# Down-projection passes: scheduling of the residual-tile prefetch around the output slots

A Trainium2 kernel in raw Bass for eight cores, reviewed for correctness before it was run.

## The reference

~~~python
import numpy as np
import jax
import jax.numpy as jnp
def _softmax(x, axis=-1):
    return jax.nn.softmax(x, axis=axis)
def _gelu(x):
    return jax.nn.gelu(x, approximate=True)
def _silu(x):
    return jax.nn.silu(x)
def _sigmoid(x):
    return jax.nn.sigmoid(x)
def _layernorm(x, axis=-1, eps=1e-5):
    m = jnp.mean(x, axis=axis, keepdims=True)
    v = jnp.var(x, axis=axis, keepdims=True)
    return (x - m) / jnp.sqrt(v + eps)
def _scatter_add(tgt, idx, src, axis=0):
    return tgt.at[idx].add(src)
def _segment_sum(src, seg, n):
    return jax.ops.segment_sum(src, seg, n)
kernel_name = 'mk_seq_preln_d1_jaxref_2048_65b3bd'
def setup_inputs(seed: int = 0):
    np.random.seed(seed)
    _w = jnp.asarray
    def _L0_attn_setup():
        import jax, jax.numpy as jnp
        import numpy as np
        BATCH, SEQ, D_MODEL, D_STATE = (4, 4096, 2048, 1024)
        key = jax.random.key(seed)
        kx, kb, kc = jax.random.split(key, 3)
        x = jax.random.normal(kx, (BATCH, SEQ, D_MODEL), dtype=jnp.float32)
        B = jax.random.normal(kb, (D_STATE, D_MODEL), dtype=jnp.float32) * 0.01
        C = jax.random.normal(kc, (D_MODEL, D_STATE), dtype=jnp.float32) * 0.01
        D = jnp.zeros((D_MODEL,), dtype=jnp.float32)
        return {'x': x, 'B': B, 'C': C, 'D': D}
    _L0_attn_in = _L0_attn_setup()
    def _L0_ffn_setup():
        import jax, jax.numpy as jnp
        import numpy as np
        DIM = 2048
        HID = 5632
        ZERO_POINT = 128.0
        def _qlinear(x, wq, scale):
            W = (wq.astype(jnp.float32) - ZERO_POINT) * scale[:, None]
            return jnp.einsum('bsd,hd->bsh', x, W)
        key = jax.random.key(seed)
        ks = jax.random.split(key, 7)
        B, S = (4, 2048)
        sg = jax.random.uniform(ks[1], (HID,)) * (0.02 / np.sqrt(DIM)) + 0.0001
        su = jax.random.uniform(ks[3], (HID,)) * (0.02 / np.sqrt(DIM)) + 0.0001
        sd = jax.random.uniform(ks[5], (DIM,)) * (0.02 / np.sqrt(HID)) + 0.0001
        return {'x': jax.random.normal(ks[0], (B, S, DIM), dtype=jnp.float32), 'wq_gate': jax.random.randint(ks[2], (HID, DIM), 0, 256, dtype=jnp.int32), 's_gate': sg, 'wq_up': jax.random.randint(ks[4], (HID, DIM), 0, 256, dtype=jnp.int32), 's_up': su, 'wq_down': jax.random.randint(ks[6], (DIM, HID), 0, 256, dtype=jnp.int32), 's_down': sd}
    _L0_ffn_in = _L0_ffn_setup()
    _d = {
        "L0_attn_x": _L0_attn_in["x"],
        "L0_attn_B": _L0_attn_in["B"],
        "L0_attn_C": _L0_attn_in["C"],
        "L0_attn_D": _L0_attn_in["D"],
        "L0_ffn_wq_gate": _L0_ffn_in["wq_gate"],
        "L0_ffn_s_gate": _L0_ffn_in["s_gate"],
        "L0_ffn_wq_up": _L0_ffn_in["wq_up"],
        "L0_ffn_s_up": _L0_ffn_in["s_up"],
        "L0_ffn_wq_down": _L0_ffn_in["wq_down"],
        "L0_ffn_s_down": _L0_ffn_in["s_down"],
    }
    _x0 = _d["L0_attn_x"]
    _d["L0_attn_x"] = jax.random.normal(jax.random.fold_in(jax.random.key(seed), 1), (16, 2048, 2048), dtype=_x0.dtype)
    del _x0
    return _d
def reference(L0_attn_x, L0_attn_B, L0_attn_C, L0_attn_D, L0_ffn_wq_gate, L0_ffn_s_gate, L0_ffn_wq_up, L0_ffn_s_up, L0_ffn_wq_down, L0_ffn_s_down):
    def _L0_attn_ref(x, B, C, D):
        import jax, jax.numpy as jnp
        import numpy as np
        BATCH, SEQ, D_MODEL, D_STATE = (4, 4096, 2048, 1024)
        state = jnp.tanh(jnp.einsum('bsd,nd->bsn', x, B))
        return jnp.einsum('bsn,dn->bsd', state, C) + D * x
    def _L0_ffn_ref(x, wq_gate, s_gate, wq_up, s_up, wq_down, s_down):
        import jax, jax.numpy as jnp
        import numpy as np
        DIM = 2048
        HID = 5632
        ZERO_POINT = 128.0
        def _qlinear(x, wq, scale):
            W = (wq.astype(jnp.float32) - ZERO_POINT) * scale[:, None]
            return jnp.einsum('bsd,hd->bsh', x, W)
        gate = _qlinear(x, wq_gate, s_gate)
        gate = jax.nn.silu(gate)
        up = _qlinear(x, wq_up, s_up)
        return _qlinear(gate * up, wq_down, s_down)
    x = L0_attn_x
    x = x + _L0_attn_ref(_layernorm(x, axis=-1), L0_attn_B, L0_attn_C, L0_attn_D)
    x = x + _L0_ffn_ref(_layernorm(x, axis=-1), L0_ffn_wq_gate, L0_ffn_s_gate, L0_ffn_wq_up, L0_ffn_s_up, L0_ffn_wq_down, L0_ffn_s_down)
    return x
~~~

## The kernel before

This version failed with a data race:

~~~text
RaceCondition: Single-core race (core 0)
WRITE(X1S4) without proper synchronization with prior op READ(X1S4) that updates L_OUTP4 to 48, but this WRITE only waited on L_OUTP4 >= 32. The prior op is SDMA packets on SWDGE queue 0 (qPoolDynamic) engines 0,1,2,3,4,5,6,7,8,9,10,11,12,13,14,15 (#258 on engine 0).
Prior Instruction I-12338 :  PL DMACopy out=[dt.float32@out_set+2098688:[[2048, 128], [1, 512]]] in=[dt.float32@X1S4_set:[[512, 128], [1, 512]]] queue=qPoolDynamic mode=Copy oob_is_err=True cce_op=AluOpType.bypass single_packet=False ant_dge_precooked=False  update:S[L_OUTP4]+=16
Current Instruction I-12365 :  PL TensorTensor out=[dt.float32@X1S4_set:[[512, 128], [1, 512]]] in=[dt.float32@X1S6_set:[[512, 128], [1, 512]], dt.float32@X1S4_set:[[512, 128], [1, 512]]] op=AluOpType.add  update:S[POOL_DONE]++1
~~~

Parts that the change does not touch are left out, as marked.

~~~python
import numpy as np
import concourse.bass as bass
import concourse.mybir as mybir
from concourse.bass_utils import run_bass_kernel_spmd
from contextlib import ExitStack
F32 = mybir.dt.float32
BF16 = mybir.dt.bfloat16
FP16 = mybir.dt.float16
I32 = mybir.dt.int32
AF = mybir.ActivationFunctionType
ALU = mybir.AluOpType
NCORE = 8
TOK = 4096
D = 2048
NST = 1024
HID = 5632
DC = D // 128
NCH = NST // 128
HC = HID // 128
SL = 4
NBLK = TOK // 512
NT = TOK // 128
PT = 1024
NPASS = TOK // PT
GT = PT // 128
NSET = HC
NDT = SL * 11
NX = 10
NRING = 6
NLQ = 4
NXS = 6
NX1 = 8
NTMP = 2
EPS = 1e-5
# ... lines 35 to 38 left out
class Stream:
# ... lines 40 to 44 left out
    def wait(self, *tokens):
        for t in tokens:
# ... lines 47 to 54 left out
            self.passed[sem.name] = value
            self.ops.append(lambda e, s=sem, v=value: e.wait_ge(s, v))
    def do(self, fn, *tokens, mark=True):
        self.wait(*tokens)
        if not mark:
            self.ops.append(fn)
            return None
        self.n += 1
        self.ops.append(lambda e, f=fn: f(e).then_inc(self.sem, 1))
        return (self.sem, self.n)
    def dma(self, lane, fn, *tokens):
        self.wait(*tokens)
        lane.n += 16
        self.ops.append(lambda e, f=fn: f(e).then_inc(lane.sem, 16))
        return (lane.sem, lane.n)
    def run(self, engine):
        for op in self.ops:
            op(engine)
def build_nc():
    nc = bass.Bass("TRN2", target_bir_lowering=False)
    xin = nc.dram_tensor("xin", [TOK, D], F32, kind="ExternalInput").ap()
    wgi = nc.dram_tensor("wgi", [HC, 128, D], I32, kind="ExternalInput").ap()
    wui = nc.dram_tensor("wui", [HC, 128, D], I32, kind="ExternalInput").ap()
    wdi = nc.dram_tensor("wdi", [SL * 11, 128, D], I32, kind="ExternalInput").ap()
    bmi = nc.dram_tensor("bmi", [NCH, 128, D], F32, kind="ExternalInput").ap()
    cmi = nc.dram_tensor("cmi", [SL, 2, 128, D], F32, kind="ExternalInput").ap()
    sgc = nc.dram_tensor("sgc", [128, HC], F32, kind="ExternalInput").ap()
    suc = nc.dram_tensor("suc", [128, HC], F32, kind="ExternalInput").ap()
    sdb = nc.dram_tensor("sdb", [SL, 128, 512], F32, kind="ExternalInput").ap()
    dbc = nc.dram_tensor("dbc", [128, D], F32, kind="ExternalInput").ap()
    ident = nc.dram_tensor("ident", [128, 128], FP16, kind="ExternalInput").ap()
    out = nc.dram_tensor("out", [TOK, D], F32, kind="ExternalOutput").ap()
    gu_img = nc.dram_tensor("gu_img", [NSET, 128, 4, 1024], FP16, kind="Internal").ap()
    d_img = nc.dram_tensor("d_img", [SL * 11, 128, D], BF16, kind="Internal").ap()
    ds_img = nc.dram_tensor("ds_img", [2, 7, 128, HC // 2, 512], BF16, kind="Internal").ap()
    x1_d = nc.dram_tensor("x1_d", [TOK, D], F32, kind="Internal").ap()
    h2_d = nc.dram_tensor("h2_d", [TOK, D], FP16, kind="Internal").ap()
    with ExitStack() as ctx:
        E = ctx.enter_context
        SGC = E(nc.sbuf_tensor("SGC", [128, HC], F32))
        SUC = E(nc.sbuf_tensor("SUC", [128, HC], F32))
        IDENT = E(nc.sbuf_tensor("IDENT", [128, 128], FP16))
        NEGH = E(nc.sbuf_tensor("NEGH", [128, 1], F32))
        NEGZ = E(nc.sbuf_tensor("NEGZ", [128, 1], F32))
        VART = E(nc.sbuf_tensor("VART", [128, 12], F32))
        RSTDT = E(nc.sbuf_tensor("RSTDT", [128, 12], F32))
        NMRT = E(nc.sbuf_tensor("NMRT", [128, 12], F32))
        NMT = E(nc.sbuf_tensor("NMT", [128, 12], F32))
        BNS = E(nc.sbuf_tensor("BNS", [128, 6, 4, 6], F32))
        BNA = E(nc.sbuf_tensor("BNA", [128, 6, 2], F32))
        with ExitStack() as actx:
            A = actx.enter_context
            WB = A(nc.sbuf_tensor("WB", [128, NCH, DC, 128], BF16))
            WC = A(nc.sbuf_tensor("WC", [128, SL, NCH, 512], BF16))
            SFM = A(nc.sbuf_tensor("SFM", [128, NCH, 512], BF16))
            HTM = [A(nc.sbuf_tensor(f"HTM{i}", [128, D], FP16)) for i in range(4)]
            TD = [A(nc.sbuf_tensor(f"TD{i}", [128, 512], F32)) for i in range(2)]
            DBC = A(nc.sbuf_tensor("DBC", [128, D], F32))
            H2T = [A(nc.sbuf_tensor(f"H2T{i}", [128, D], FP16)) for i in range(2)]
            XT = [None] * NX
            for i in (8, 9, 0, 1, 2, 3, 4, 5, 6, 7):
                XT[i] = A(nc.sbuf_tensor(f"XT{i}", [128, D], F32))
            HFM1 = A(nc.sbuf_tensor("HFM1", [128, DC, 512], FP16))
            TDV = A(nc.sbuf_tensor("TDV", [128, 512], F32))
        with ExitStack() as sctx:
            BST = [sctx.enter_context(nc.sbuf_tensor(f"BSTP{i}", [128, 8 * 1024], F32))
                   for i in range(1)]
            BST = [sctx.enter_context(nc.sbuf_tensor(f"BST{i}", [128, D], F32))
                   for i in range(4)]
        with ExitStack() as rctx:
            RING, SDT = [], []
            for i in range(2):
                RING += [rctx.enter_context(nc.sbuf_tensor(f"RING{i}_{j}", [128, D], BF16))
                         for j in range(3)]
                SDT.append(rctx.enter_context(nc.sbuf_tensor(f"SDT{i}", [128, 512], F32)))
        SETW = [E(nc.sbuf_tensor(f"SETW{i}", [128, 7, 1024], FP16)) for i in range(2)]
        TP = [None] * 8
        def tp_over(i, j):
            with ExitStack() as tctx:
                for k in range(i, j):
                    TP[k] = tctx.enter_context(nc.sbuf_tensor(f"TP{k}", [128, 512], F32))
        tp_over(0, 2)
        LQA = E(nc.sbuf_tensor("LQA", [128, 1024], I32))
        GFM = [E(nc.sbuf_tensor("GFM0", [128, HC // 2, PT], BF16))]
        with ExitStack() as xctx:
            X1S = [xctx.enter_context(nc.sbuf_tensor(f"X1S{i}", [128, 512], F32))
                   for i in range(NX1)]
        with ExitStack() as xctx:
            JW = [xctx.enter_context(nc.sbuf_tensor(f"JW{i}", [128, 4, 512], BF16))
                  for i in range(2)]
            JS = [xctx.enter_context(nc.sbuf_tensor(f"JS{i}", [128, 2, 512], BF16))
                  for i in range(4)]
        with ExitStack() as xctx:
            xctx.enter_context(nc.sbuf_tensor("X1SP", [128, 6 * 512], F32))
            LQD = xctx.enter_context(nc.sbuf_tensor("LQD", [128, 1024], I32))
        E(nc.sbuf_tensor("X1SR", [128, NX1 * 512], F32))
        GFM.append(E(nc.sbuf_tensor("GFM1", [128, HC // 2, PT], BF16)))
        with ExitStack() as xctx:
            JS.append(xctx.enter_context(nc.sbuf_tensor("JS4", [128, 2, 512], BF16)))
        tp_over(6, 8)
        TMP = [TP[6], TP[7]]
        E(nc.sbuf_tensor("TPR", [128, 1024], F32))
        with ExitStack() as xctx:
            GY = xctx.enter_context(nc.sbuf_tensor("GY", [128, HC // 2, 512], BF16))
            xctx.enter_context(nc.sbuf_tensor("GYP", [128, 5 * 1024], BF16))
            GX = xctx.enter_context(nc.sbuf_tensor("GX", [128, HC // 2, 512], BF16))
        HS = E(nc.sbuf_tensor("HS", [128, 7, 8, 512], FP16))
        tp_over(2, 6)
        LQB = [E(nc.sbuf_tensor(f"LQB{i}", [128, 1024], I32)) for i in range(2)]
        LQ = [LQA, LQB[0], LQB[1], LQD]
        SDP = E(nc.sbuf_tensor("SDP", [128, 512], F32))
        PS = E(nc.psum_tensor("PS", [128, 8, 512], F32))
        def lane(name):
            return Lane(E(nc.semaphore(name)))
        SP = Stream(E(nc.semaphore("SP_DONE")))
        ACT = Stream(E(nc.semaphore("ACT_DONE")))
        DVE = Stream(E(nc.semaphore("DVE_DONE")))
        POOL = Stream(E(nc.semaphore("POOL_DONE")))
        PE = Stream(E(nc.semaphore("PE_DONE")))
        L_X = [lane(f"L_X{i}") for i in range(NX)]
        L_BST = [lane(f"L_BST{i}") for i in range(4)]
        L_CON = [lane(f"L_CON{i}") for i in range(4)]
        L_X1W = [lane(f"L_X1W{i}") for i in range(NX)]
        L_H2W = [lane(f"L_H2W{i}") for i in range(2)]
        L_TP = [lane(f"L_TP{i}") for i in range(4)]
        L_TPH = [lane(f"L_TPH{i}") for i in range(GT)]
        L_LQ = [lane(f"L_LQ{i}") for i in range(NLQ)]
        L_RING = [lane(f"L_RING{i}") for i in range(NRING)]
        L_IMG = [lane(f"L_IMG{i}") for i in range(NRING)]
        L_SET = [lane(f"L_SET{i}") for i in range(2)]
        L_SIMG = [lane(f"L_SIMG{i}") for i in range(2)]
        L_X1 = [lane(f"L_X1_{i}") for i in range(NX1)]
        L_OUT = [lane(f"L_OUT{i}") for i in range(NX1)]
        L_SD = [lane(f"L_SD{i}") for i in range(2)]
        L_OUTP = [lane(f"L_OUTP{i}") for i in range(NXS)]
        L_JW = [lane(f"L_JW{i}") for i in range(2)]
        L_JS = [lane(f"L_JS{i}") for i in range(7)]
# ... lines 192 to 355 left out
        OPERANDS = {5: (4, 3), 4: (3, 1), 1: (5, 4), 3: (0, 2), 2: (6, 0), 7: (1, 6), 6: (2, 5)}
        ORDER = (5, 4, 1, 3, 2, 7, 6)
        BANK_OF = {5: 0, 4: 1, 1: 2, 3: 0, 2: 1, 7: 2, 6: 0}
# ... lines 359 to 431 left out
        NEED = {5: "w4", 1: "w5", 2: "w6", 7: "d1", 6: "d2"}
# ... lines 433 to 515 left out
            bank_free[base + 1] = [v, c21]
            product(7)
            c11 = tt(T0, bk[2], T0, ALU.add, prod[q, 7], u)
            bank_free[base + 2] = c11
            t_user[t0] = leave(i0, 0, T0[:], c11)
            product(6)
            c22 = tt(T1, bk[0], T1, ALU.add, prod[q, 6], v)
            bank_free[base] = c22
            t_user[t1] = leave(i1, 1, T1[:], c22)
        def ring_of(k):
            return k % NRING if k < 42 else k - 39
        def get_tile(p, k):
            if k >= NDT:
                return
            r = ring_of(k)
            free = [ring_done.get(r)] + buf_free[r // 3]
            if p == 0:
                i = 4 * NSET + 2 * k
                for h in range(2):
                    bf = lq_buf(i + h)
                    tok = DVE.do(lambda e, h=h, bf=bf: e.tensor_scalar(
                        RING[r][:, h * 1024:(h + 1) * 1024], LQ[bf][:], -128.0, None, ALU.add),
                        lq_loaded[i + h], ring_img.get(r), *free)
                    lq_user[bf] = tok
                    load_next_lq(i + h)
                tile_img[k] = POOL.dma(
                    L_IMG[r], lambda e: e.dma_start(out=d_img[k], in_=RING[r][:]), tok)
                ring_img[r] = tile_img[k]
            else:
                tok = SP.dma(
                    L_RING[r], lambda e: e.dma_start(out=RING[r][:], in_=d_img[k]),
                    tile_img[k], *free)
            w_ready[k] = tok
        w_ready = {}
        x1_ready = {}
        x1_out = {}
        tmp_user = [None] * NTMP
        def load_x1(slot, gi, s, *free):
            x1_ready[slot] = ACT.dma(
                L_X1[slot], lambda e: e.dma_start(
                    out=X1S[slot][:], in_=x1_d[gi * 128:(gi + 1) * 128, s * 512:(s + 1) * 512]),
                x1_stored[gi], x1_out.get(slot), *free)
        def store_out(queue, slot, gi, s, tok):
            x1_out[slot] = queue.dma(
                (L_OUTP if queue is POOL else L_OUT)[slot], lambda e: e.dma_start(
                    out=out[gi * 128:(gi + 1) * 128, s * 512:(s + 1) * 512], in_=X1S[slot][:]), tok)
        def load_sd(i, dst, s, *free):
            return ACT.dma(L_SD[i], lambda e: e.dma_start(out=dst[:], in_=sdb[s]), *free)
        js_tok = {}
        js_read = [None, None]
        SUMS = {1: (0, 0, 1, 1, ALU.add), 3: (1, 0, 1, 1, ALU.subtract),
                4: (0, 1, 0, 0, ALU.subtract), 6: (0, 0, 1, 0, ALU.add), 7: (0, 1, 1, 1, ALU.add)}
        def job_load(u, *free):
            for i in range(2):
                k = (2 * (u // 11) + i) * 11 + u % 11
                js_read[i] = SP.dma(
                    L_JW[i], lambda e, i=i, k=k: e.dma_start(
                        out=JW[i][:].rearrange("p c m -> p (c m)"), in_=d_img[k]),
                    tile_img[k], *free, *[js_tok.get((u - 1, x)) for x in range(1, 8)])
        def job_sum(u):
            jj, j = u // 11, u % 11
            def half(i, odd):
                return JW[i][:, odd::2, :]
            for n, x in enumerate((1, 3, 4, 6, 7)):
                i0, o0, i1, o1, op = SUMS[x]
                tok = DVE.do(lambda e, n=n, i0=i0, o0=o0, i1=i1, o1=o1, op=op: e.tensor_tensor(
                    JS[n][:], half(i0, o0), half(i1, o1), op), *js_read, js_tok.get((u - 1, x)))
                js_tok[u, x] = POOL.dma(L_JS[n], lambda e, n=n, x=x: e.dma_start(
                    out=ds_img[jj, x - 1, :, 2 * j:2 * j + 2, :], in_=JS[n][:]), tok)
            for x, i, odd in ((2, 0, 0), (5, 1, 1)):
                js_tok[u, x] = POOL.dma(L_JS[5 + i], lambda e, x=x, i=i, odd=odd: e.dma_start(
                    out=ds_img[jj, x - 1, :, 2 * j:2 * j + 2, :], in_=half(i, odd)), js_read[i])
        PRODUCTS = [(0, x) for x in (3, 4, 5, 2, 1, 6, 7)] + [(1, x) for x in (7, 6, 1, 5, 2, 3, 4)]
        GSUM = {5: (0, 0, 1, 0, ALU.add), 2: (0, 1, 1, 1, ALU.add), 1: (0, 0, 1, 1, ALU.add),
                6: (0, 1, 0, 0, ALU.subtract), 7: (1, 0, 1, 1, ALU.subtract)}
        GSUM_AT = {0: (2, 3), 3: (4,), 4: (5,), 5: (6,), 8: (9,), 9: (10,), 10: (11,)}
        GSUM_FREE = {2: None, 3: None, 4: 2, 5: 3, 6: 4, 9: 7, 10: 8, 11: 9}
        def down_products(p):
            more = p + 1 < NPASS
            last = prod[NSET * p + NSET - 1, 6]
            g_done = (DVE.sem, DVE.n)
            h0, h1 = slice(0, 512), slice(512, 1024)
            gsum_tok = {}
            done = {}
            ring_at = {}
            tiles = [(i, c0) for i in range(14) for c0 in range(0, 22, 4)]
            tp_use = [None] * 8
            bank_read = {}
            out_n = [0]
            sd_tok = {0: load_sd(0, SDP, 0, sd_last[0]), 1: load_sd(1, SDT[1], 1, *buf_free[1])}
            SD = {0: SDP, 1: SDT[1]}
            outs = []
            for i, cells in ((2, "12"), (3, "21"), (5, "22"), (6, "11"), (12, "12 22"), (13, "21 11")):
                for g in range(4):
                    for cell in cells.split():
                        outs.append((GT * p + 4 * (cell[0] == "2") + g,
                                     2 * (i > 7) + (cell[1] == "2")))
            def x1_ahead(n, *free):
                if n < len(outs):
                    load_x1(n % NXS, *outs[n], *free)
            def get(t):
                if t >= len(tiles):
                    return
                i, c0 = tiles[t]
                jj, x = PRODUCTS[i]
                nc_ = min(4, 22 - c0)
                r = t % NRING
                w_ready[t] = SP.dma(
                    L_RING[r], lambda e: e.dma_start(
                        out=RING[r][:, 0:nc_ * 512].rearrange("p (c m) -> p c m", c=nc_),
                        in_=ds_img[jj, x - 1, :, c0:c0 + nc_, :]),
                    ring_at.get(t - NRING), *buf_free[r // 3],
                    *[js_tok[11 * jj + j, x] for j in range(c0 // 2, (c0 + nc_) // 2)])
            def gsum(i):
                x = PRODUCTS[i][1]
                dst = (GX, GY)[i % 2 if i < 7 else (i + 1) % 2]
                a, ta, b, tb, op = GSUM[x]
                free = done[GSUM_FREE[i]] if GSUM_FREE[i] is not None else last
                for h in range(2):
                    cs = slice(11 * h, 11 * h + 11)
                    gsum_tok[i, h] = DVE.do(lambda e, cs=cs: e.tensor_tensor(
                        dst[:, cs, :], GFM[a][:, cs, (h0, h1)[ta]], GFM[b][:, cs, (h0, h1)[tb]],
                        op), free, g_done)
            def operand(i, c, g):
                x = PRODUCTS[i][1]
                if x == 3:
                    return GFM[0][:, c, g * 128:(g + 1) * 128], gmul_tok[2 * c, 0]
                if x == 4:
                    return GFM[1][:, c, 512 + g * 128:512 + (g + 1) * 128], gmul_tok[2 * c + 1, 1]
                k = i if (i, 0) in gsum_tok else {7: 6, 8: 5}[i]
                buf = (GX, GY)[i % 2 if i < 7 else (i + 1) % 2]
                return buf[:, c, g * 128:(g + 1) * 128], gsum_tok[k, c // 11]
            def product(i):
                base = 4 * (i % 2)
                fresh = i not in (2, 3, 6, 9, 12, 13)
                mm = {}
                groups = [[0], [1], [2], [3], [4, 5]]
                if not more and i == 13:
                    groups = [[0, 1, 2, 3, 4, 5]]
                for grp in groups:
                    for g in range(4):
                        bank = base + g
                        for gt in grp:
                            t = 6 * i + gt
                            c0 = tiles[t][1]
                            if gt == 0:
                                PE.wait(bank_free[bank] if fresh else bank_read[bank])
                            PE.wait(w_ready[t])
                            for c in range(c0, min(c0 + 4, 22)):
                                lhs, ready = operand(i, c, g)
                                PE.wait(ready)
                                tok = PE.do(lambda e, lhs=lhs, t=t, c=c, c0=c0, bank=bank: e.matmul(
                                    PS[:, bank, :], lhs,
                                    RING[t % NRING][:, (c - c0) * 512:(c - c0 + 1) * 512],
                                    start=(fresh and c == 0), stop=(c == 21),
                                    skip_group_check=not fresh),
                                    mark=(c == min(c0 + 4, 22) - 1))
                        mm[g] = tok
                    for gt in grp:
                        ring_at[6 * i + gt] = tok
                        ring_done[(6 * i + gt) % NRING] = tok
                    for gt in grp:
                        if not (i == 13 and gt > 0 and len(grp) > 2):
                            get(6 * i + gt + 5)
                done[i] = tok
                return mm
            def dve(out_, in0, in1, op, *tokens):
                return DVE.do(lambda e: e.tensor_tensor(out_, in0, in1, op), *tokens)
            def leave(i, src, tok, use):
                n = out_n[0]
                out_n[0] += 1
                gi, s = outs[n]
                slot = n % NXS
                sdt = SD[s % 2]
                t = n % NTMP
                if use is None:
                    src_s = X1S[6 + t]
                    scaled = dve(src_s[:], src, sdt[:], ALU.mult, tok, sd_tok[s % 2], tmp_user[t])
                else:
                    src_s = TP[use]
                    scaled = dve(src_s[:], src_s[:], sdt[:], ALU.mult, tok, sd_tok[s % 2])
                sd_last[s % 2] = scaled
                eng = DVE if not more and i == 13 and use is None else POOL
                added = eng.do(lambda e: e.tensor_tensor(
                    X1S[slot][:], src_s[:], X1S[slot][:], ALU.add), scaled, x1_ready[slot])
                if use is None:
                    tmp_user[t] = added
                else:
                    tp_use[use] = added
                store_out(ACT if eng is DVE else POOL, slot, gi, s, added)
                ahead.append(n + NXS)
                return scaled
            def reads(i, mm):
                for g in range(4):
                    bank = 4 * (i % 2) + g
                    ps = PS[:, bank, :]
                    a, b = 2 * g, 2 * g + 1
                    A, B = TP[a], TP[b]
                    if i in (0, 7):
                        tok = ACT.do(lambda e, A=A, ps=ps: e.activation(A[:], ps, AF.Copy), mm[g],
                                     tp_use[a], *([] if i else tp_first))
                        bank_read[bank] = tp_use[a] = tok
                        continue
                    if i == 1:
                        tok = tp_use[a] = dve(A[:], A[:], ps, ALU.add, mm[g], tp_use[a])
                    elif i == 2:
                        c12 = leave(i, ps, mm[g], None)
                        tok = tp_use[b] = dve(B[:], A[:], ps, ALU.subtract, tp_use[a], *tp_first)
                    elif i == 3:
                        c21 = leave(i, ps, mm[g], None)
                        tok = tp_use[a] = dve(A[:], A[:], ps, ALU.subtract, tp_use[a], tp_use[b], c21)
                    elif i == 4:
                        tok = tp_use[a] = dve(A[:], A[:], ps, ALU.add, mm[g], tp_use[a])
                    elif i in (5, 6):
                        u, U = ((a, A), (b, B))[i == 6]
                        tok = tp_use[u] = dve(U[:], U[:], ps, ALU.add, mm[g], tp_use[u])
                        leave(i, None, tok, u)
                    elif i == 8:
                        tok = tp_use[a] = dve(A[:], ps, A[:], ALU.subtract, mm[g], tp_use[a])
                    elif i == 9:
                        tok = tp_use[b] = ACT.do(lambda e, B=B, ps=ps: e.activation(
                            B[:], ps, AF.Copy), mm[g], tp_use[b])
                        tok = tp_use[a] = dve(A[:], A[:], ps, ALU.add, tok, tp_use[a])
                    elif i in (10, 11):
                        tok = tp_use[b] = dve(B[:], B[:], ps, ALU.subtract, mm[g], tp_use[b])
                        tok = tp_use[a] = dve(A[:], A[:], ps, ALU.subtract, tp_use[a])
                    else:
                        u, U = ((a, A), (b, B))[i == 13]
                        leave(i, ps, mm[g], None)
                        tok = tp_use[u] = dve(U[:], U[:], ps, ALU.add, tp_use[u])
                        leave(i, None, tok, u)
                    bank_read[bank] = bank_free[bank] = tok
            for n in range(NXS):
                x1_ahead(n, *x1_first)
            for t in range(5):
                get(t)
            ahead = []
            for i in range(14):
                for k in GSUM_AT.get(i, ()):
                    gsum(k)
                if more and i == 12:
                    for step in range(5):
                        hs_add(p + 1, step, done[11])
                mm = product(i)
                if i < 12:
                    for n in ahead:
                        x1_ahead(n)
                    ahead.clear()
                if more and i == 13:
                    buf_free[0] = [ring_done[r] for r in range(3)]
                    set_load(p + 1, 0)
                    set_add(p + 1, 0)
                reads(i, mm)
                if i >= 12:
                    for n in ahead:
                        x1_ahead(n)
                    ahead.clear()
                if i == 6:
                    for j in range(2):
                        sd_tok[j] = load_sd(j, SD[j], 2 + j, sd_last[j])
                if more and i == 10:
                    load_h2(p + 1, range(GT), SP, done[10], last)
            mm_dn[p] = done[13]
            if more:
                buf_free[1] = [ring_done[r] for r in range(3, 6)] + [sd_last[1]]
                set_load(p + 1, 1)
                buf_free["t"] = [tp_use[i] for i in range(6)]
        stage = [BST[0], BST[1], BST[2], BST[3], XT[6], XT[7], XT[8], XT[9]]
        stage_lane = [L_BST[0], L_BST[1], L_BST[2], L_BST[3], L_X[6], L_X[7], L_X[8], L_X[9]]
        b_loaded = {}
        def load_b(n):
            b_loaded[n] = SP.dma(stage_lane[n], lambda e: e.dma_start(out=stage[n][:], in_=bmi[n]))
        def cast_b(n):
            b_cast[n] = DVE.do(lambda e: e.tensor_copy(
                WB[:, n, :, :], stage[n][:].rearrange("p (c m) -> p c m", c=DC)), b_loaded[n])
        c_loaded = {}
        def load_c(i):
            s, h, stg = i // 2, i % 2, 6 + i % 4
            c_loaded[i] = SP.dma(
                L_X[stg], lambda e: e.dma_start(out=XT[stg][:], in_=cmi[s, h]),
                b_cast[4 + i] if i < 4 else c_cast[(i - 4) // 2, (i - 4) % 2])
        def cast_c(i):
            s, h, stg = i // 2, i % 2, 6 + i % 4
            c_cast[s, h] = DVE.do(lambda e: e.tensor_copy(
                WC[:, s, 4 * h:4 * h + 4, :],
                XT[stg][:].rearrange("p (n m) -> p n m", n=4)), c_loaded[i], b_cast[3])
        negh = POOL.do(lambda e: e.memset(NEGH[:], -0.5))
        negz = POOL.do(lambda e: e.memset(NEGZ[:], -128.0))
        load_x(0, SP)
        load_x(1, SP)
        ident_loaded = SP.dma(L_CON[3], lambda e: e.dma_start(out=IDENT[:], in_=ident))
        load_x(2, SP)
        load_x(3, SP)
        dbc_loaded = SP.dma(L_CON[0], lambda e: e.dma_start(out=DBC[:], in_=dbc))
        for n in range(NCH):
            load_b(n)
        for t in range(5):
            if t < 4:
                ln1_stats(t)
                ln1_apply(t)
            if t > 0:
                transpose_pe(t - 1)
        for step in dterm_steps([(t, c) for c in range(4) for t in range(4)]):
            step()
        for n in range(NCH):
            cast_b(n)
        for i in range(4):
            load_c(i)
        ACT.dma(L_CON[1], lambda e: e.dma_start(out=SGC[:], in_=sgc))
        ACT.dma(L_CON[2], lambda e: e.dma_start(out=SUC[:], in_=suc))
        sg_loaded = (L_CON[1].sem, 16)
        su_loaded = (L_CON[2].sem, 16)
        dsteps = []
        late_mm = []
        def dterm(n):
            for _ in range(min(n, len(dsteps))):
                dsteps.pop(0)()
        for b in range(NBLK):
            nb = b + 1
            more = nb < NBLK
            nxt = [4 * nb + t for t in range(4)]
            ahead = [4 * (b + 2) + t for t in range(4) if b + 2 < NBLK]
            tanhs = [None] * NCH
            if more and b > 0:
                if b == 1:
                    for g in range(4):
                        ln2_stats(0, g)
                for t in range(4 if b > 1 else 2):
                    ln1_stats(nxt[t])
            for n in range(NCH):
                if b > 1:
                    if n == (4 if b == 2 else 1):
                        ln2_apply(b - 1, 3)
                    if b == NBLK - 2 and n == 3:
                        load_h2(0, range(4), SP, *[x1_stored[gi] for gi in (22, 23)],
                                *[ln2_applied[gi] for gi in (22, 23)])
                    if not more and n in (4, 5, 6):
                        hs_add(0, n - 2, x1_stored[26], x1_stored[27],
                               ln2_applied[26], ln2_applied[27])
                    if more and n in (2, 4, 6):
                        ln1_apply(nxt[n // 2 - 1])
                        dsteps += dterm_steps([(nxt[n // 2 - 1], c) for c in range(4)])
                        dterm(4 if n < 6 else 0)
                elif b == 1:
                    if n in (1, 2, 4, 5):
                        ln2_apply(0, n - 1 - n // 4)
                        if n < 3:
                            load_x(9 + n, SP)
                    if n in (2, 4, 6):
                        dterm(4)
                        for c in range(2 if n == 4 else 4 if n == 6 else 0):
                            if (7, c) not in dterm_done:
                                dterm_dve(7, c)
                    if n == 6:
                        ln1_apply(nxt[0])
                tanhs[n] = tanh(b, n, mm_b(b, n))
                if b == 1 and n == 5:
                    ln1_stats(10)
                    ln1_stats(11)
            if b == 0:
                for i in range(4):
                    cast_c(i)
                for i in range(4, 8):
                    load_c(i)
                load_x(4, SP)
                load_x(5, SP)
            elif more:
                for t in range(1 if b == 1 else 3, 4):
                    ln1_apply(nxt[t])
                for t in range(4):
                    transpose_h1(nxt[t], SP)
                if b == 1:
                    dsteps += dterm_steps([(gi, c) for gi in nxt[:3] for c in range(4)])
                for gi in ahead[:2]:
                    load_x(gi, SP)
            else:
                buf_free["lq", 2] = buf_free[0] = buf_free[1] = [mm_b_last[b]]
                buf_free["lq", 3] = [dterm_done[NT - 2, 3], dterm_done[NT - 2, 2]]
                for i in range(4):
                    load_lq(i, ACT)
            order = [(g, s) for s in range(SL) for g in range(4)] if b == 0 else \
                    [(g, s) for g in range(4) for s in range(SL)]
            for m, (g, s) in enumerate(order):
                if b == 0 and g == 0 and s in (1, 2):
                    cast_c(2 * s + 2)
                    cast_c(2 * s + 3)
                    for i in (2 * s + 2, 2 * s + 3):
                        SP.wait(c_cast[s + 1, i % 2])
                        load_x(i + 2, SP)
                mm = mm_c(b, g, s, m, tanhs)
                if b == 0 and s == SL - 1:
                    ln1_stats(nxt[g])
                    late_mm.append(mm)
                    continue
                ev = tile_ev[g] = evac_c(b, g, s, m, mm)
                if 0 < b < NBLK - 1 and s == 2 and g > 0:
                    ln2_apply(b, g - 1)
                if s == SL - 1:
                    store_x1(b, g, ev)
                    if 0 < b < NBLK - 1:
                        ln2_stats(b, g)
                dterm(1)
                if more and b > 0 and m in (3, 6, 9, 12):
                    dterm_dve(nxt[3], m // 3 - 1)
                if b > 0 and m in (9, 13):
                    for gi in ahead[m // 4:m // 4 + 1]:
                        load_x(gi, SP)
                if b == NBLK - 2 and m == 11:
                    load_h2(0, range(4, 8), SP, *[x1_stored[gi] for gi in (24, 25)],
                            *[ln2_applied[gi] for gi in (24, 25)])
                if not more and m in (3, 6):
                    hs_add(0, m // 3 - 1, mm_b_last[b])
                if not more and m in (4, 13):
                    for k in range(4):
                        set_piece(m // 13, k, ACT if k < 2 else POOL)
                if not more and m == 10:
                    set_add(0, 0)
            if b == 0:
                for t in range(5):
                    if t < 4:
                        ln1_apply(nxt[t])
                    if t > 0:
                        transpose_pe(nxt[t - 1])
                for g in range(4):
                    tile_ev[g] = evac_c(b, g, SL - 1, 12 + g, late_mm[g])
                    store_x1(b, g, tile_ev[g])
                dsteps += dterm_steps([(gi, c) for gi in nxt[:3] for c in range(4)])
                dterm(4)
            elif b == 1:
                dterm(16)
        b = NBLK - 1
        last_dterm = [dterm_done[NT - 2, 3], dterm_done[NT - 2, 2], dterm_done[NT - 1, 3]]
        buf_free["t"] = [last_dterm, *tp_done]
        buf_free["g0"] = [mm_c_last[b], last_dterm, tp_done[0], sg_loaded]
        buf_free["g1"] = [last_dterm]
        sd_last = {0: None, 1: None}
        for p in range(NPASS):
            for n in range(NSET):
                if 1 < n + 1 < NSET:
                    if p == 0:
                        set_piece(n + 1, 2, POOL)
                        set_piece(n + 1, 3, POOL)
                    else:
                        set_load(p, n + 1)
# ... lines 960 to 1057 left out
def kernel(L0_attn_x, L0_attn_B, L0_attn_C, L0_attn_D,
# ... lines 1059 to 1061 left out
    B = np.ascontiguousarray(np.asarray(L0_attn_B, dtype=np.float32))
    C = np.ascontiguousarray(np.asarray(L0_attn_C, dtype=np.float32))
# ... lines 1064 to 1094 left out
~~~

## The change

In `down_products`, the down projection runs fourteen Strassen products per call and sends 32 output tiles through six residual slots `X1S[0..5]`. The change makes each output of products 12 and 13 request the next residual tile for its slot as soon as its own store has been queued. Earlier products keep collecting their requests in `ahead`, which are issued after the following product's matmuls. This gives the eight outputs of each late product a fresh `x1_ready` token even though there are only six slots.

~~~diff
--- before.py
+++ after.py
@@ -702,9 +702,12 @@
                     tmp_user[t] = added
                 else:
                     tp_use[use] = added
                 store_out(ACT if eng is DVE else POOL, slot, gi, s, added)
-                ahead.append(n + NXS)
+                if i < 12:
+                    ahead.append(n + NXS)
+                else:
+                    x1_ahead(n + NXS)
                 return scaled
             def reads(i, mm):
                 for g in range(4):
                     bank = 4 * (i % 2) + g
@@ -765,9 +768,9 @@
                     buf_free[0] = [ring_done[r] for r in range(3)]
                     set_load(p + 1, 0)
                     set_add(p + 1, 0)
                 reads(i, mm)
-                if i >= 12:
+                if i == 11:
                     for n in ahead:
                         x1_ahead(n)
                     ahead.clear()
                 if i == 6:
~~~

## The check

The check is the build for the chip, then a run in the instruction-level simulator with its race detector on. The run must end, and the outputs must be finite and agree with the reference within bounds. The ways it can end:

A. it passes
B. a data race: two accesses to the same memory (SBUF, PSUM or DRAM) that nothing orders, a PSUM bank conflict among them
C. a semaphore race: a wait that different increments can meet, or an increment or clear that is not ordered with a wait and can change what the wait sees
D. deadlock or hang: instructions wait on each other for ever, whether the build finds the cycle, the simulator stops, or the run times out
E. NaN or inf turns up in an output or on the way
F. wrong values: finite, but they differ from the reference by more than the check allows
G. a read of memory that was never written or still holds another tile's data, or an access out of bounds
H. the build refuses the kernel: no space, an operand or instruction that the hardware rules do not allow, or a check of the builder such as low-precision accumulation
I. the chip stops the program with an error

## The review, before the run

**The reported race.** `outs` gives products 2, 3, 5 and 6 four outputs each, and products 12 and 13 eight each. Product 12 covers n=16..23, so n=16 and n=22 both use slot 4 within one `reads(12)`. The old code put off `x1_ahead(22)` until after `reads(12)`, so n=22 added with a stale `x1_ready[4]`. That matches the message (row 1024, column 1536: p=1, product 12).

**Slots after the change.**
- Initial loads cover n=0..5. Flushes before `reads(3)`, `reads(4)`, `reads(6)` and `reads(7)` load 6–9, 10–13, 14–17 and 18–21.
- In `reads(12)`, `leave(16)` queues its store and then load 22, `leave(17)` load 23, and so on. In `reads(13)`, `leave(24)` and `leave(25)` queue loads 30 and 31.
- Each load waits on `x1_out.get(slot)`, which `store_out` has just set. Store, load, add, store form a chain per slot, so `L_X1`, `L_OUTP` and `L_OUT` never have two open increments. Safe.
- `ahead` is empty at product 12, since product 11 has no `leave`. Safe.

**Deadlock.** Every new ACT wait names a token already emitted. Program order is a topological order, so ACT may stall but no cycle forms.

**Scratch tiles.** `X1S[6+t]` waits on `tmp_user[t]`, and `TP` waits on `tp_use`. `SDT[1]` reloads after `sd_last[1]`. Safe.

**Algebra.** With `SUMS` and `GSUM` as the usual Strassen factors:
- Products 0–6 give M3+M5, M4+M2, M1−M2+M3+M6 and M4−M5+M1+M7.
- Products 7–13 give the same four blocks.
- The non-fresh products (2, 3, 6, 9, 12, 13) accumulate on the right bank parity. Correct.

**HS over GX/GY.** `load_h2` waits on `done[10]` and `hs_add` on `done[11]`. Products 12 and 13 read `GFM` directly. Safe as far as the shown code goes.

**Weight ring.** The earlier run stopped in pass 1, so the last pass has never been simulated. Tiles use `RING[t % 6]`. The prologue fetches t=0..4, and each consumed tile calls `get(6 * i + gt + 5)`. The lookahead is therefore five. Before product 13, tiles up to 82 have been requested, the last by product 12 with gt=5. Tile 83 is requested only after tile 78, by gt=0 of product 13.

With groups `[[0], [1], …]` that request precedes the use of tile 83. In the last pass the code sets `groups = [[0, 1, 2, 3, 4, 5]]`. All four token groups then run through gt=5 before the `get` loop is reached, so `PE.wait(w_ready[t])` for t=83 is emitted before `get(83)`.

No KeyError follows, because `w_ready` is shared and still holds pass 2's token for key 83. That `L_RING[5]` value is below the one PE already waited on for tile 77, so it orders nothing.

`get(83)` is emitted afterwards. It waits on `ring_at.get(t - NRING)`, which is `ring_at[77]` from product 12, plus old `buf_free` and `js_tok` tokens. It does not wait for product 13.

The SP DMA into `RING[5]` can therefore start when product 12 ends, while product 13's matmuls for c=20 and 21 read `RING[5]` with no wait on that load. If the DMA lands first, PE reads without having waited for its `L_RING5` increment. If PE reads first, it uses tile 77 and the DMA overwrites under an unsynchronised reader. Both are races. The Trainium skill's page on DMA states that only the full completion increment tells a consumer that the data has landed. The guard `gt > 0 and len(grp) > 2` only skips requests past tile 83, so it does not help.

This is the place that deserves the least trust. The one escape would be that omitted code never runs `down_products` for p=3, but its `not more` branches say it does.

A 4%, B 88%, C 1%, D 2%, E 0.5%, F 2.5%, G 1%, H 0.5%, I 0.5%

Forecast: B

## The result

The version failed with a data race.

~~~text
RaceCondition: Single-core race (core 0)
READ(RING1_2) without proper synchronization with prior op WRITE(RING1_2) that updates L_RING5 to 672, but this READ only waited on L_RING5 >= 656. The prior op is SDMA packets on HWDGE queue of SP (qSPDynamicHW) engines 0,1,2,3,4,5,6,7,8,9,10,11,12,13,14,15 (#837 on engine 0).
Prior Instruction I-1845 :  SP DMACopy out=[dt.bfloat16@RING1_2_set:[[2048, 128], [1, 1024]]] in=[dt.bfloat16@ds_img_set+14428160:[[11264, 128], [1, 1024]]] queue=qSPDynamicHW mode=Copy oob_is_err=True cce_op=AluOpType.bypass single_packet=False ant_dge_precooked=True  update:S[L_RING5]+=16
Current Instruction I-31645 :  PE Matmult out=[dt.float32@PS_set+2048:[[4096, 128], [1, 512]]] in=[dt.bfloat16@RING1_2_set:[[2048, 128], [1, 512]], dt.bfloat16@GFM1_set+20992:[[22528, 128], [1, 128]]] start_tensor_calc=False stop_tensor_calc=False tile_size=(128, 128) tile_position=(0, 0) 
~~~

## The repair

A later version passed the same check. Against the failing version:

~~~diff
--- before.py
+++ after.py
@@ -607,21 +607,23 @@
             outs = []
             for i, cells in ((2, "12"), (3, "21"), (5, "22"), (6, "11"), (12, "12 22"), (13, "21 11")):
                 for g in range(4):
                     for cell in cells.split():
                         outs.append((GT * p + 4 * (cell[0] == "2") + g,
                                      2 * (i > 7) + (cell[1] == "2")))
             def x1_ahead(n, *free):
                 if n < len(outs):
                     load_x1(n % NXS, *outs[n], *free)
+            w_got = set()
             def get(t):
-                if t >= len(tiles):
+                if t >= len(tiles) or t in w_got:
                     return
+                w_got.add(t)
                 i, c0 = tiles[t]
                 jj, x = PRODUCTS[i]
                 nc_ = min(4, 22 - c0)
                 r = t % NRING
                 w_ready[t] = SP.dma(
                     L_RING[r], lambda e: e.dma_start(
                         out=RING[r][:, 0:nc_ * 512].rearrange("p (c m) -> p c m", c=nc_),
                         in_=ds_img[jj, x - 1, :, c0:c0 + nc_, :]),
                     ring_at.get(t - NRING), *buf_free[r // 3],
@@ -646,18 +648,19 @@
                 buf = (GX, GY)[i % 2 if i < 7 else (i + 1) % 2]
                 return buf[:, c, g * 128:(g + 1) * 128], gsum_tok[k, c // 11]
             def product(i):
                 base = 4 * (i % 2)
                 fresh = i not in (2, 3, 6, 9, 12, 13)
                 mm = {}
                 groups = [[0], [1], [2], [3], [4, 5]]
                 if not more and i == 13:
                     groups = [[0, 1, 2, 3, 4, 5]]
+                    get(6 * i + 5)
                 for grp in groups:
                     for g in range(4):
                         bank = base + g
                         for gt in grp:
                             t = 6 * i + gt
                             c0 = tiles[t][1]
                             if gt == 0:
                                 PE.wait(bank_free[bank] if fresh else bank_read[bank])
                             PE.wait(w_ready[t])
@@ -669,20 +672,19 @@
                                     RING[t % NRING][:, (c - c0) * 512:(c - c0 + 1) * 512],
                                     start=(fresh and c == 0), stop=(c == 21),
                                     skip_group_check=not fresh),
                                     mark=(c == min(c0 + 4, 22) - 1))
                         mm[g] = tok
                     for gt in grp:
                         ring_at[6 * i + gt] = tok
                         ring_done[(6 * i + gt) % NRING] = tok
                     for gt in grp:
-                        if not (i == 13 and gt > 0 and len(grp) > 2):
-                            get(6 * i + gt + 5)
+                        get(6 * i + gt + 5)
                 done[i] = tok
                 return mm
             def dve(out_, in0, in1, op, *tokens):
                 return DVE.do(lambda e: e.tensor_tensor(out_, in0, in1, op), *tokens)
             def leave(i, src, tok, use):
                 n = out_n[0]
                 out_n[0] += 1
                 gi, s = outs[n]
                 slot = n % NXS
~~~

## Which parts matter

Each of these was run through the same check:

- only the part of the repair at lines 616 to 619 (from `def get(t):`) of the failing version: failed with a data race, as before
- only the part of the repair at lines 655 to 655 (from `for grp in groups:`) of the failing version: failed with a data race ("RaceCondition: Single-core race (core 0) / WRITE(RING1_2) without proper synchronization with prior op WRITE(RING1_2) that updates L_RING5 to 672, but this WRITE only waited on L_RING5 >= 656. Both are SDMA packets (numbered per (queue, engine) ring, over the whole run, in the order their producers registered them): prior is packets on HWDGE queue of SP (qSPDynamicHW) engines 0,1,2,3,4,5,6,7,8,9,10,11,12,13,14,15 (#837 on engine 0); current is packets on HWDGE queue of SP (qSPDynamicHW) engines 0,1,2,3,4,5,6,7,8,9,10,11,12,13,14,15 (#838 on engine 0): sa")
- only the part of the repair at lines 678 to 679 (from `if not (i == 13 and gt > 0 and len(grp) > 2):`) of the failing version: failed with a data race, as before
- the repair without its part at lines 616 to 619 (from `def get(t):`) of the failing version: failed with a data race ("RaceCondition: Single-core race (core 0) / WRITE(RING1_2) without proper synchronization with prior op WRITE(RING1_2) that updates L_RING5 to 672, but this WRITE only waited on L_RING5 >= 656. Both are SDMA packets (numbered per (queue, engine) ring, over the whole run, in the order their producers registered them): prior is packets on HWDGE queue of SP (qSPDynamicHW) engines 0,1,2,3,4,5,6,7,8,9,10,11,12,13,14,15 (#837 on engine 0); current is packets on HWDGE queue of SP (qSPDynamicHW) engines 0,1,2,3,4,5,6,7,8,9,10,11,12,13,14,15 (#838 on engine 0): sa")
- the repair without its part at lines 655 to 655 (from `for grp in groups:`) of the failing version: failed with a data race, as before
- the repair without its part at lines 678 to 679 (from `if not (i == 13 and gt > 0 and len(grp) > 2):`) of the failing version: passed the check

## Why

**The fault.** It lies in `product`, in lines that the change does not touch. In the last pass, `if not more and i == 13:` sets `groups = [[0, 1, 2, 3, 4, 5]]`. Tile 83 is `6 * 13 + 5`, and `product` calls `get` five tiles ahead, as `get(6 * i + gt + 5)`. Product 12 therefore requests tiles up to 82, and tile 83 is requested by gt=0 of product 13.

With the usual groups, `[0]` finishes and calls `get(83)` before group `[4, 5]` emits `PE.wait(w_ready[t])` for t=83. With the single group, all six tiles are emitted for all four values of g first, and the `get` loop runs only afterwards.

`w_ready` is created once, outside `down_products`, so the early lookup finds the token that an earlier pass left under key 83. That wait is already met, and no error appears while the program is written out.

**Matching the message.**
- `RING1_2` is `RING[5]`, and 83 % 6 = 5.
- One product's block of `ds_img` holds 128 · 22 · 512 = 1441792 elements. The offset 14428160 is 10 blocks plus 20 · 512, which means jj=1, x=4, c0=20. That is `PRODUCTS[13]`, tile 83, and its two chunks give the 1024 columns written.
- The matmul reads `GFM1` at 20992 = 20 · 1024 + 512, so c=20 and g=0. It writes PSUM offset 2048, which is bank 4. This is product 13's first use of tile 83.
- `RING[5]` takes 14 loads per call of `down_products`. The values 656 and 672 are 41 and 42 increments, which fits the last two `RING[5]` loads, tiles 77 and 83, of a third call. The calls themselves lie in left-out lines.

The load waits on `ring_at.get(t - NRING)`, which is tile 77's release in product 12, so SP may start it before product 13's reads. PE reads having waited only for 656.

**The repair.**
- `get(6 * i + 5)` before the group loop requests tile 83 first, so `PE.wait(w_ready[t])` picks up the new token. Without this line the original race returns.
- `w_got` keeps the ordinary call from requesting tile 83 again. Without it the tool reports WRITE against WRITE on `RING1_2`, packets #837 and #838. The second load waits on the same tokens as the first, tile 77's release the latest of them, and nothing orders it after the first.
- Removing the guard `gt > 0 and len(grp) > 2` has no effect. It skipped only requests for tiles 84 to 88, which `if t >= len(tiles)` rejects anyway. The repair without this part passed.

The first two parts are needed together and are enough. They cure the race: PE now waits for the load it consumes, the load still waits for tile 77's readers, and it is issued once.

**The reviewed change.** The repair leaves the `x1_ahead` lines as they are, and that version passes. The change removed the `X1S4` race, and the run then reached this older fault. The evidence does not show whether the simulated matmul read new or old bytes, because the run stops at the missing order.

## On a chip

Yes, it could do harm: nothing makes PE wait for tile 83, so product 13 could multiply with tile 77's leftover weights or a partly landed load and give finite, wrong output values. This rests on the code and on the Trainium skill's page "DMA: Bandwidth & Descriptors", which says that only the full completion increment means the data has landed. How often the load would lose that race on hardware is not shown.

## The review in hindsight

The review was right in letter and cause, and it named the tile, the buffer and the lane before this version was run.

The deciding step was to compare request order with use order under the special grouping: "All four token groups then run through gt=5 before the `get` loop is reached". It got there by counting the lookahead to exactly five, so that tile 82 was the last one requested before product 13.

The second step that mattered was asking why no KeyError would expose the mistake. The shared `w_ready` supplies an old token whose value lies below the wait already made for tile 77, and the tool's 656 against 672 fits that.

It also judged correctly that the guard on the `get` loop does not help, and the run of the repair without that part agrees. It closed the changed `x1_ahead` lines as safe, and the repaired version keeps them and passes.

## What to carry to other kernels

When a special case regroups a loop that mixes use and prefetch, compare the prefetch distance with the largest group: a group of six with a lookahead of five uses a tile before it is requested. A token table that outlives one pass can hide this, because the lookup may return an old token that is already met instead of failing. If the request is moved earlier, make sure the original call does not issue it a second time. After a fix for a reported race, read the code that the stopped run never reached as well as the changed lines.
